# A change to a kernel

A Trainium2 kernel in raw Bass. Each change is traced through the code before it is run; then its result is given, and at the end why.

## The inputs

The reference program's inputs, by name, type and shape:

~~~text
x: float32 [12500, 256]
src: int32 [200000]
dst: int32 [200000]
L0_gnn_eps: float32 [1]
L0_gnn_W1: float32 [256, 512]
L0_gnn_b1: float32 [512]
L0_gnn_W2: float32 [512, 256]
L0_gnn_b2: float32 [256]
L0_gnn_gamma: float32 [256]
L0_gnn_beta: float32 [256]
L0_ffn_gate_w: float32 [256, 8]
L0_ffn_gate_b: float32 [8]
L0_ffn_w1: float32 [8, 256, 1024]
L0_ffn_b1: float32 [8, 1024]
L0_ffn_w2: float32 [8, 1024, 256]
L0_ffn_b2: float32 [8, 256]
~~~

## The kernel

This version passes the check below. Parts that the changes do not touch are left out, as marked.

~~~python
from contextlib import ExitStack
from dataclasses import dataclass
import numpy as np
import concourse.bass as bass
from concourse import mybir
ALU = mybir.AluOpType
ACT = mybir.ActivationFunctionType
AX = mybir.AxisListType
RMAX = bass.bass_isa.ReduceOp.max
F32 = mybir.dt.float32
F16 = mybir.dt.float16
I32 = mybir.dt.int32
P = 128
N = 12500
D = 256
NE = 200000
NX = 8
F = 1024
CAP = -(-5 * N // (4 * NX))
DK = D // P
H1 = 2 * D
H1C = H1 // P
FC = F // P
QT = 4
QN = QT * P
NQ = -(-N // QN)
NB = NQ * QT
ET = -(-NE // P)
EFULL = NE // P
# ... lines 30 to 36 stand in the diff
FIRST = tuple(sum(sum(tiles) for tiles in UNIT_TILES[:u]) for u in range(NU + 1))
HT = FIRST[NU]
PHASES = []
GROUP_OF = []
_tile = _group = 0
for _end, _g in GROUPS:
    PHASES.append((_tile, _end - _tile, _g, _group))
    GROUP_OF += [_group + i // _g for i in range(_end - _tile)]
    _group += (_end - _tile) // _g
    _tile = _end
HG = _group
SINGLE = 40 * RG
NG = -(-(ET - HT) // GT)
NIT = -(-NG // RG)
EP = HT + NG * GT
PT = 4
NP = EP // PT
PAD_DST = NB * P - QN + 255
HI = 98
KEY = HI * TW
OH = KEY + P
CW = P + 8
XK = 4
SLOTS = QN * -(-CAP // QN)
SG = SLOTS // QN
ROW = D + 12
R5 = 5
X_SCALE, W_SCALE, MID_SCALE = 2.0 ** 10, 2.0 ** 8, 2.0 ** 4
EPS = 1e-5
SKIP = float(1 << 24)
assert NQ % R5 == 0 and D == 2 * P and PAD_DST >= N
assert EP % PT == 0 and HT % PT == 0 and HI * P >= N and KEY <= 2 * D
MIX = 4
PIECES = 2
TILES, MIXED = {}, {}
_at, _tile = 0, 0
for _u, _all in enumerate(UNIT_TILES):
    for _n in _all:
        TILES[_at] = range(_tile, _tile + _n)
        _tile += _n
        _at += 1
    for _i in range(MIX):
# ... lines 79 to 91 stand in the diff
for _g in range(NG):
    if not BOUNDS or closed_before(_g) != BOUNDS[-1][2]:
        BOUNDS.append([_g, _g + 1, closed_before(_g)])
    BOUNDS[-1][1] = _g + 1
CONSTS = 6 + len(BOUNDS)
IDLE = NB - 2 + P * P
def walk(engine, stages, count, ring):
    def step(s):
        for stage, lag in stages:
            if 0 <= s - lag < count:
                stage(s - lag, (s - lag) % ring, (s - lag) // ring)
    for s in range(ring):
        step(s)
    with engine.Fori(1, count // ring - 1) as it:
        for j in range(ring):
            for stage, lag in stages:
                stage(it * ring + j - lag, (j - lag) % ring, it if j >= lag else it - 1)
    for s in range(count - ring, count + max(lag for _, lag in stages)):
        step(s)
def wait_count(engine, sem, value, register, step=1):
    if isinstance(value, int):
        engine.wait_ge(sem, value)
    else:
        engine.wait_ge(sem, register)
        engine.reg_add(register, register, step)
def counter(engine, name, start):
    register = engine.alloc_register(name)
    engine.reg_mov(register, start)
    return register
def at(q, n=1):
    return bass.ds(q * n, n)
def kernel_program(nc, x, src, dst, src_tail, dst_tail, eps, W1, b1, W2, b2, gamma, beta, gate_w, gate_b,
                   w1, xb1, w2, xb2, out):
    table = nc.dram_tensor("table", (P, NB, 2 * D), F16, kind="Internal").ap()
    rows_of = nc.dram_tensor("rows_of", (P, EP), I32, kind="Internal").ap()
    targets = nc.dram_tensor("targets", (P, EP), I32, kind="Internal").ap()
    buf = nc.dram_tensor("slot_rows", (NX * SLOTS, ROW), F32, kind="Internal").ap()
    with ExitStack() as whole:
        def keep(name, shape, dt):
            return whole.enter_context(nc.sbuf_tensor(name, shape, dt))
        ident = keep("ident", [P, P], F32)
        epsc = keep("epsc", [P, 1], F32)
        w1f = keep("w1f", [P, DK, F], F32)
        w2f = keep("w2f", [P, FC, D], F32)
        b1f = keep("b1f", [P, FC], F32)
        with ExitStack() as gnn:
            def hold(name, shape, dt):
                return gnn.enter_context(nc.sbuf_tensor(name, shape, dt))
            nodes = hold("nodes", [P, NQ, QT * D], F32)
            stats = hold("stats", [P, DK, NQ * 6], F32)
            gam = hold("gam", [P, DK], F32)
            bet = hold("bet", [P, DK], F32)
            with ExitStack() as edges:
                def lend(name, shape, dt):
                    return edges.enter_context(nc.sbuf_tensor(name, shape, dt))
                plan = Plan(
                    cold=lend("cold", [P, NG * GT], F32), key=lend("key", [P, HT], F32), low=lend("low", [P, HT], F32),
                    words=lend("words", [P, NG], I32), cols=lend("cols", [P, HG], I32),
                    unit=lend("unit", [P, NU], I32), least=lend("least", [P, NG], F32),
                    above=lend("above", [P, NG], F32), below=lend("below", [P, NG], F32),
                    upper=lend("upper", [P, NU], F32), lower=lend("lower", [P, NU], F32),
                    general=lend("general", [P, 1], I32), base=lend("base", [P, NB], F32),
                    iota=lend("iota", [P, KEY], F16), ring=lend("ring", [P, 2 * P], F16),
                    selfs=lend("selfs", [P, 1], F32), counts=lend("counts", [P, HI, CW], F16))
                W1s = lend("W1s", [P, DK, H1], F32)
                W2s = lend("W2s", [P, H1C, D], F32)
                b1s = lend("b1s", [P, H1C], F32)
                b2s = lend("b2s", [P, DK], F32)
                stage_norm(nc, x, src, dst, src_tail, dst_tail, eps, W1, b1, W2, b2, gamma, beta, table, rows_of,
                           targets, ident, epsc, nodes, plan, w1f, w2f, W1s, W2s, b1s, b2s, gam, bet)
                stage_edges(nc, table, rows_of, targets, buf, ident, nodes, plan, stats, w1f, w2f, W1, W2, W1s, W2s, b1s,
                            b2s)
            stage_route(nc, x, gate_w, gate_b, buf, out, ident, epsc, nodes, stats, gam, bet, w1, xb1, w2,
                        w1f, w2f, b1f)
        stage_experts(nc, buf, w1, xb1, w2, xb2, out, ident, w1f, w2f, b1f)
@dataclass
class Plan:
    cold: object
    key: object
    low: object
# ... lines 172 to 187 left out
def stage_norm(nc, x, src, dst, src_tail, dst_tail, eps, W1, b1, W2, b2, gamma, beta, table, rows_of, targets,
               ident, epsc, nodes, plan, w1f, w2f, W1s, W2s, b1s, b2s, gam, bet):
    with ExitStack() as ctx:
# ... lines 191 to 221 left out
        WRONGS = (HT - 1, HG, HT - 16, NG, NU, 1, SINGLE)
# ... lines 223 to 238 left out
        with nc.Block() as block_:
            @block_.sync
            def _(sp):
                def load(q, j, rnd):
                    if not (isinstance(rnd, int) and rnd == 0):
                        sp.wait_ge(s_xn, q - R5 + 1)
                    if isinstance(q, int) and q == NQ - 1:
                        sp.dma_start(xin[:, j, 0, :], x[q * QN:q * QN + P, :]).then_inc(s_x[j], 16)
                        sp.dma_start(xin[0:N - q * QN - P, j, 1, :], x[q * QN + P:N, :]).then_inc(s_x[j], 16)
                    else:
                        sp.dma_start(xin[:, j, :, :],
                                     x[at(q, QN), :].rearrange("(t p) d -> p t d", p=P)).then_inc(s_x[j], 16)
# ... lines 251 to 263 left out
                for it in range(1, NQ // R5 - 1):
                    for j in range(R5):
                        store(it * R5 + j - R5, j, it - 1)
                        load(it * R5 + j, j, it)
# ... lines 268 to 271 left out
                for q in range(NQ - R5, NQ):
                    store(q - R5, q % R5, q // R5 - 1)
                    load(q, q % R5, q // R5)
                for q in range(NQ - R5, NQ):
                    store(q, q % R5, q // R5)
                for j in range(R5):
                    sp.wait_ge(s_tab[j], 16 * (NQ // R5))
                sp.wait_ge(s_kept, 32)
            @block_.gpsimd
            def _(pool):
# ... lines 282 to 305 left out
            def _(act):
# ... lines 307 to 326 left out
                walk(act, [(std, 0), (parts, 1)], NQ, R5)
                act.wait_ge(s_w, 64)
            @block_.vector
            def _(dve):
# ... lines 331 to 342 left out
                def stat(q, j, rnd):
                    if isinstance(q, int) and q == NQ - 1:
# ... lines 345 to 390 left out
                def windows():
# ... lines 392 to 412 left out
                    also(nc.vector.scalar_tensor_tensor(out=wrong[6], in0=block8[:, 1, 0:SINGLE], scalar=-float(P - 4),
                                                        in1=block8[:, 0, 0:SINGLE], op0=ALU.add, op1=ALU.add))
# ... lines 415 to 470 left out
                def ranges(q, j, rnd):
# ... lines 472 to 477 left out
                    if q == NQ - R5:
                        windows()
                    if q == NQ - R5 + 1:
                        words()
                    if q == NQ - R5 + 2:
                        columns()
                walk(dve, [(stat, 0), (norm, 1), (low, 2), (ranges, 0)], NQ, R5)
                dve.wait_ge(s_rng, link[0])
def stage_edges(nc, table, rows_of, targets, buf, ident, nodes, plan, stats, w1f, w2f, W1, W2, W1s, W2s, b1s,
                b2s):
    with ExitStack() as ctx:
# ... lines 489 to 495 left out
        BANKS = 4
        LAST = P * -(-(N - (NQ - 1) * QN) // P)
# ... lines 498 to 500 left out
        OWN = NQ // 2
# ... lines 502 to 508 left out
        hT = sb("e_hT", [P, DK, QN], F32)
        hrow = hT[:, :, :].rearrange("p k (t d) -> p (k t) d", d=D)
        mid = sb("e_mid", [P, H1C, QN], F32)
# ... lines 512 to 518 left out
        up = psum("e_up", [P, 2, QN], F32)
# ... lines 520 to 524 left out
        s_hot, s_rel, s_sum, s_add, s_flush = sem("e_hot_s"), sem("e_rel_s"), sem("e_sum"), sem("e_add"), sem("e_flush")
        s_hrow, s_turn, s_hT, s_up, s_mid, s_down, s_h2 = (
            sem("e_hrow_s"), sem("e_turn"), sem("e_hT_s"), sem("e_up_s"), sem("e_mid_s"), sem("e_down_s"),
# ... lines 528 to 535 left out
        def block_no(number):
            return at(nc.s_assert_within(number, 0, NB - 1, skip_runtime_bounds_check_because="stage_norm makes it"))
        def group_no(number):
            return at(nc.s_assert_within(number, 0, NG - 1, skip_runtime_bounds_check_because="an iteration's group"))
# ... lines 540 to 545 left out
        def quads_at(n, r):
            return [q for q in ORDER[:-1] if AT[q] == (n, r)]
# ... lines 548 to 562 left out
        with nc.Block() as block:
            @block.sync
            def _(sp):
# ... lines 566 to 596 left out
            def _(pool):
# ... lines 598 to 620 left out
                with pool.Fori(0, SINGLE // RG):
# ... lines 622 to 627 left out
                with pool.Fori(0, NG // RG - SINGLE // RG - 1):
# ... lines 629 to 634 left out
                for r in range(NG % RG):
                    pool.wait_ge(s_idx[r], 16 * (NG // RG) + 16)
                    pool.wait_ge(s_free, NG - NG % RG + r + 1 - RG - SINGLE)
                    gather(r)
            @block.tensor
            def _(pe):
                turn = counter(pe, "turn", 1)
# ... lines 642 to 644 left out
                with pe.If(general_rounds(pe) > 0):
                    with pe.Fori(0, general_rounds(pe)) as g:
                        first, end_ = block_range(pe, pe.value_load(ranges_of[0:1, at(g)], min_val=0, max_val=1 << 14))
                        pe.wait_ge(s_pgot, g * (16 * PT) + 16 * PT)
                        with pe.Fori(first, end_):
                            pe.wait_ge(s_phot, turn)
                            pe.wait_ge(s_padd, turn)
                            pe.reg_add(turn, turn, 1)
# ... lines 653 to 658 left out
                        pe.wait_ge(s_psum, pe.snap(pe.snap(turn) - 1))
                        pe.sem_inc(s_pfree, 1)
                    pe.reg_mov(turn, 1)
# ... lines 662 to 664 left out
                def gathered_once(number):
# ... lines 666 to 668 left out
                    pe.wait_ge(s_add, number + 1)
# ... lines 670 to 675 left out
                def gathered(n, r):
# ... lines 677 to 680 left out
                    with pe.Fori(0, left):
                        place = pe.snap(turn) % 2
                        pe.wait_ge(s_hot, turn)
                        pe.wait_ge(s_add, turn)
                        pe.reg_add(turn, turn, 1)
# ... lines 686 to 691 left out
                    pe.wait_ge(s_sum, turn)
                    pe.sem_inc(s_free, 1)
                def count(t):
                    group = GROUP_OF[t]
                    pe.wait_ge(s_tall, t + 1)
                    nc.tensor.matmul(tally[:, group % BANKS, 0:KEY], tall[:, t % OR, KEY:OH], tall[:, t % OR, 0:KEY],
                                     start=(t == GROUP_OF.index(group)), stop=(group not in GROUP_OF[t + 1:])
# ... lines 699 to 708 left out
                def quad(q, width=QN):
                    k = ORDER.index(q)
                    if k > 0:
                        pe.wait_ge(s_h2, k * DK)
                    pe.wait_ge(s_hrow, k + 1)
                    for c in range(DK):
                        for t in range(QT):
                            ins = nc.tensor.transpose(up[:, c, t * P:(t + 1) * P],
                                                      hrow[:, t, c * P:(c + 1) * P], ident[:, :])
                    ins.then_inc(s_turn, 1)
                    pe.wait_ge(s_hT, k + 1)
                    for c in range(H1C):
                        if c >= 2:
                            pe.wait_ge(s_mid, k * H1C + (c - 1))
                        for j in range(DK):
                            ins = nc.tensor.matmul(up[:, c % 2, 0:width], W1s[:, j, c * P:(c + 1) * P],
                                                   hT[:, j, 0:width], start=(j == 0), stop=(j == DK - 1))
                        ins.then_inc(s_up, 1)
                    pe.wait_ge(s_mid, k * H1C + H1C)
                    for c in range(DK):
                        for j in range(H1C):
                            ins = nc.tensor.matmul(up[:, c, 0:width], W2s[:, j, c * P:(c + 1) * P], mid[:, j, 0:width],
                                                   start=(j == 0), stop=(j == H1C - 1))
                    ins.then_inc(s_down, 1)
                pe.reg_mov(turn, SINGLE + 1)
                pe.wait_ge(s_w, 32)
                for n in range(NIT):
                    for r in range(RG):
                        for t in tiles_at(n, r):
                            count(t)
                        if n * RG + r < SINGLE:
# ... lines 740 to 744 left out
                        for q in quads_at(n, r):
                            quad(q)
                quad(NQ - 1, LAST)
            @block.scalar
            def _(act):
# ... lines 750 to 763 left out
                def quad(q, width=QN):
                    k = ORDER.index(q)
                    act.wait_ge(s_turn, k + 1)
                    nc.scalar.activation(hT[:, :, 0:width], up[:, :, 0:width], ACT.Identity).then_inc(s_hT, 1)
                    for c in range(H1C):
                        act.wait_ge(s_up, k * H1C + (c + 1))
                        nc.scalar.activation(mid[:, c, 0:width], up[:, c % 2, 0:width], ACT.Relu,
                                             bias=b1s[:, c:c + 1]).then_inc(s_mid, 1)
                    act.wait_ge(s_down, k + 1)
                    for c in range(DK):
                        nc.scalar.activation(nodes[:, q, c * QN:c * QN + width], up[:, c, 0:width], ACT.Identity,
                                             bias=b2s[:, c:c + 1]).then_inc(s_h2, 1)
                blank(0)
                for n in range(NIT):
                    if n in SPREAD and SPREAD[n] + 1 < NU:
                        blank(SPREAD[n] + 1)
                    for r in range(RG):
                        for q in quads_at(n, r):
                            quad(q)
                quad(NQ - 1, LAST)
            @block.vector
            def _(dve):
                turn = counter(dve, "turn", 1)
# ... lines 787 to 789 left out
                for q in range(OWN, NQ):
# ... lines 791 to 793 left out
                dve.wait_ge(s_own2, NQ - OWN)
                def one_hot(rows, number, place, tiles, s_made):
                    nc.vector.tensor_scalar(rel[:, place, 0:tiles], rows, plan.base[:, block_no(number)], None,
                                            ALU.subtract).then_inc(s_made, 1)
                    dve.wait_ge(s_made, turn)
# ... lines 799 to 807 left out
                with dve.If(general_rounds(dve) > 0):
                    with dve.Fori(0, general_rounds(dve)) as g:
# ... lines 810 to 813 left out
                        with dve.Fori(first, end_) as number:
                            one_hot(somef[:, :], dve.snap(number), 0, PT, s_prel).then_inc(s_phot, 1)
                            dve.wait_ge(s_psum, turn)
                            dve.wait_ge(s_padd, turn)
                            add_sums(0, dve.snap(number)).then_inc(s_padd, 1)
                            dve.reg_add(turn, turn, 1)
                    dve.wait_ge(s_padd, turn)
                    nc.vector.memset(sums[:, 0, 0:D], 0.0).then_inc(s_cleared, 1)
                    dve.wait_ge(s_cleared, 1)
                    dve.reg_mov(turn, 1)
                dve.sem_inc(s_sum, 1)
                dve.sem_inc(s_add, 1)
                dve.reg_mov(turn, SINGLE + 1)
                last_group = counter(dve, "last_group", SINGLE - 1)
                flushed = [0]
                def add_window(place, group):
                    for b, mask in ((0, plan.above), (1, plan.below)):
                        row = blocks_of[:, block_no(dve.snap(dve.snap(last) + b)), :].rearrange("p a d -> p (a d)")
                        ins = nc.vector.scalar_tensor_tensor(
                            out=row, in0=sums[:, place, 0:D], scalar=mask[:, group], in1=row,
                            op0=ALU.mult, op1=ALU.add)
                    return ins
                def gathered_once(number):
                    place = (number + 1) % 2
                    nc.vector.tensor_scalar(rel[:, place, :], plan.cold[:, number * GT:(number + 1) * GT],
                                            plan.least[:, at(number)], None, ALU.subtract).then_inc(s_rel, 1)
                    word = dve.value_load(plan.words[0:1, at(number)], min_val=0, max_val=1 << 21)
                    shift = dve.snap(dve.snap(word // P) % P)
                    dve.wait_ge(s_rel, number + 1)
                    for t in range(GT):
                        ins = nc.vector.tensor_scalar(hot[:, place, t, :], plan.ring[:, ring_at(shift)],
                                                      rel[:, place, t:t + 1], None, ALU.is_equal)
                    ins.then_inc(s_hot, 1)
                    dve.wait_ge(s_sum, number + 1)
                    dve.wait_ge(s_add, number + 1)
                    add_window(1 - place, at(max(number - 1, 0))).then_inc(s_add, 1)
                    dve.reg_mov(last, dve.snap(word % P))
                def gathered(n, r):
                    word = dve.value_load(plan.words[0:1, at(n * RG + r)], min_val=0, max_val=1 << 21)
                    block, windows = dve.snap(word % P), dve.snap(word // (P * P))
                    shift = dve.snap(dve.snap(word // P) % P)
                    group = dve.snap(n * RG + r) if not isinstance(n, int) else n * RG + r
                    with dve.Fori(0, windows) as window:
                        place = dve.snap(dve.snap(turn) % 2)
                        nc.vector.tensor_scalar(rel[:, place, :], plan.cold[:, at(n * RG + r, GT)],
                                                plan.least[:, at(n * RG + r)], plan.base[:, block_no(dve.snap(window))],
                                                ALU.subtract, ALU.subtract).then_inc(s_rel, 1)
                        dve.wait_ge(s_rel, turn)
                        for t in range(GT):
                            ins = nc.vector.tensor_scalar(hot[:, place, t, :], plan.ring[:, ring_at(shift)],
                                                          rel[:, place, t:t + 1], None, ALU.is_equal)
                        ins.then_inc(s_hot, 1)
                        dve.wait_ge(s_sum, turn)
                        dve.wait_ge(s_add, turn)
                        add_window(dve.snap(1 - place), group_no(dve.snap(last_group))).then_inc(s_add, 1)
                        dve.reg_mov(last, dve.snap(block + window))
                        dve.reg_mov(last_group, group)
                        dve.reg_add(turn, turn, 1)
                def then(ins):
                    flushed[0] += 1
                    ins.then_inc(s_spread, 1)
                    dve.wait_ge(s_spread, flushed[0])
                def one_hots(t):
                    dve.wait_ge(s_tile, t + 1)
                    nc.vector.tensor_scalar(tall[:, t % OR, 0:KEY], plan.iota[:, :], plan.key[:, t:t + 1], None,
                                            ALU.is_equal)
                    nc.vector.tensor_scalar(tall[:, t % OR, KEY:OH], plan.iota[:, 0:P], plan.low[:, t:t + 1], None,
                                            ALU.is_equal).then_inc(s_tall, 1)
                def count(group):
                    last_tile = len(GROUP_OF) - 1 - GROUP_OF[::-1].index(group)
                    column = dve.value_load(plan.cols[0:1, group:group + 1], min_val=0, max_val=P - 1)
                    dve.wait_ge(s_tile, OR + last_tile + 1)
                    if group > 0:
                        dve.wait_ge(s_count, group)
                    place = counts[:, :, bass.ds(column, TW)]
                    nc.vector.tensor_tensor(place, place, tally[:, group % BANKS, 0:KEY].rearrange("p (k d) -> p k d", d=TW),
                                            ALU.add).then_inc(s_count, 1)
                def counted(t):
                    one_hots(t)
                    unit = max(u for u in range(NU) if FIRST[u] <= t)
                    if t == FIRST[unit] or GROUP_OF[t - 1] != GROUP_OF[t]:
                        group = GROUP_OF[t] - (BANKS - 1)
                        if group == GROUP_OF[FIRST[unit]]:
                            dve.wait_ge(s_blank, (unit + 1) * COUNT_ZEROS)
                        if group >= GROUP_OF[FIRST[unit]]:
                            count(group)
                def fold(u):
                    for group in range(GROUP_OF[FIRST[u + 1] - 1] - (BANKS - 2), GROUP_OF[FIRST[u + 1] - 1] + 1):
                        count(group)
                    dve.wait_ge(s_count, GROUP_OF[FIRST[u + 1] - 1] + 1)
                    wide = counts[:, :, 0:CW - P]
                    nc.vector.tensor_tensor(wide, wide, counts[:, :, P:CW], ALU.add).then_inc(s_fold, 1)
                def spread(u, turns):
                    first = dve.snap(dve.value_load(plan.unit[0:1, u:u + 1], min_val=0, max_val=N) // P)
                    dve.wait_ge(s_used, (u + 1) * (MIX * RG * PIECES + 1) + 2)
                    dve.wait_ge(s_add, turns)
                    for half in range(2):
                        for b, mask in ((0, plan.upper), (1, plan.lower)):
                            row = blocks_of[:, block_no(dve.snap(first + b)), :].rearrange("p a d -> p (a d)")
                            ins = nc.vector.scalar_tensor_tensor(
                                out=row, in0=tally[:, BANKS - 1, half * D:(half + 1) * D], scalar=mask[:, u:u + 1], in1=row,
                                op0=ALU.mult, op1=ALU.add)
                            then(ins)
                def measure(q, width=QN):
# ... lines 918 to 927 stand in the diff
                    if n in MIXED and MIXED[n][1] == 0:
                        fold(MIXED[n][0])
                    for r in range(RG):
                        for t in tiles_at(n, r):
                            counted(t)
                        if n * RG + r < SINGLE:
                            gathered_once(n * RG + r)
                        elif n * RG + r < NG:
                            gathered(n, r)
# ... lines 937 to 947 stand in the diff
    sp.dma_start(w2f[:, :, :], w2[at(e), :, :].rearrange("a (k p) d -> p (a k) d", p=P)).then_inc(signal, 16)
    with nc.allow_non_contiguous_dma(reason="small vector"):
        sp.dma_start(b1f[:, :], xb1[at(e), :].rearrange("a (c p) -> p (a c)", p=P)).then_inc(signal, 16)
def stage_route(nc, x, gate_w, gate_b, buf, out, ident, epsc, nodes, stats, gam, bet, w1, xb1, w2, w1f, w2f, b1f):
    with ExitStack() as ctx:
        def sb(name, shape, dt):
            return ctx.enter_context(nc.sbuf_tensor(name, shape, dt))
        def psum(name, shape, dt):
            return ctx.enter_context(nc.psum_tensor(name, shape, dt))
        def sem(name):
            return ctx.enter_context(nc.semaphore(name))
        bnv = sb("r_bnv", [P, DK, 2], F32)
        bns = sb("r_bns", [P, DK], F32)
        bnr = sb("r_bnr", [P, DK], F32)
        scale = sb("r_scale", [P, DK], F32)
        ms = sb("r_ms", [P, DK], F32)
        shift = sb("r_shift", [P, DK], F32)
        gw = sb("r_gw", [P, DK, NX], F32)
        gb = sb("r_gb", [P, NX], F32)
        gwh = sb("r_gwh", [P, DK, NX], F16)
        gwl = sb("r_gwl", [P, DK, NX], F16)
        ones = sb("r_ones", [P, P], F16)
        tri = sb("r_tri", [P, P], F16)
        rev = sb("r_rev", [P, NX], F32)
        node1 = sb("r_node1", [P, NB], F32)
        xin = sb("r_xin", [P, R5, QT, D], F32)
        row = sb("r_row", [P, R5, QT, ROW], F32)
        hbn = sb("r_hbn", [P, DK, QN], F32)
        xn = sb("r_xn", [P, QT, D], F32)
        xTh = sb("r_xTh", [P, DK, QN], F16)
        xTl = sb("r_xTl", [P, DK, QN], F16)
        st = sb("r_st", [P, R5, QT, 6], F32)
        mv = sb("r_mv", [P, R5, QT, 2], F32)
        sd = sb("r_sd", [P, R5, QT], F32)
        lg = sb("r_lg", [P, QT, NX], F32)
        mx = sb("r_mx", [P, QT], F32)
        cand = sb("r_cand", [P, QT, NX], F32)
        best = sb("r_best", [P, QT], F32)
        hot = sb("r_hot", [P, QT, NX], F16)
        more = sb("r_more", [P, NX], F32)
        seen = sb("r_seen", [P, R5, NX], F16)
        mine = sb("r_mine", [P, QT, NX], F32)
        pos = sb("r_pos", [P, QT], F32)
        slot = sb("r_slot", [P, QT], F32)
        over = sb("r_over", [P, QT], F32)
        slot2 = sb("r_slot2", [P, QT], F32)
        pad = sb("r_pad", [P, NB], F32)
        offset = sb("r_offset", [P, NB], F32)
        slots = sb("r_slots", [P, R5, QT], I32)
        turned = psum("r_turned", [P, QT, D], F32)
        back = psum("r_back", [P, DK, QN], F32)
        logit = psum("r_logit", [P, QT, NX], F32)
        count = psum("r_count", [P, QT, NX], F32)
        s_gw, s_const, s_tri, s_rows, s_bn = sem("r_gw_s"), sem("r_const"), sem("r_tri_s"), sem("r_rows"), sem("r_bn")
        s_bnsd, s_gwh, s_gwl, s_xlo, s_ones, s_offset = (
            sem("r_bnsd"), sem("r_gwh_s"), sem("r_gwl_s"), sem("r_xlo"), sem("r_ones_s"), sem("r_offset_s"))
        s_w = sem("r_w")
        s_x = [sem(f"r_x{j}") for j in range(R5)]
        s_out = [sem(f"r_out{j}") for j in range(R5)]
        s_scat = [sem(f"r_scat{j}") for j in range(R5)]
        s_hbn, s_turn, s_x2, s_var, s_std, s_rstd, s_xn, s_back, s_xT, s_logit = (
            sem("r_hbn_s"), sem("r_turn"), sem("r_x2_s"), sem("r_var"), sem("r_std"), sem("r_rstd"), sem("r_xn_s"),
            sem("r_back_s"), sem("r_xT_s"), sem("r_logit_s"))
        s_stat, s_hotv, s_hot, s_count, s_slotv, s_slot, s_node = (
            sem("r_stat"), sem("r_hotv"), sem("r_hot_s"), sem("r_count_s"), sem("r_slotv"), sem("r_slot_s"),
            sem("r_node_s"))
        with nc.Block() as block:
            @block.sync
            def _(sp):
                sp.dma_start(gw[:, :, :], gate_w.rearrange("(k p) e -> p k e", p=P)).then_inc(s_gw, 16)
                sp.dma_start(gb[:, :], gate_b.unsqueeze(0).broadcast_to((P, NX))).then_inc(s_gw, 16)
                def load(q, j, rnd):
                    if not (isinstance(rnd, int) and rnd == 0):
                        sp.wait_ge(s_x2, q - R5 + 1)
                    if isinstance(q, int) and q == NQ - 1:
                        sp.dma_start(xin[:, j, 0, :], x[q * QN:q * QN + P, :]).then_inc(s_x[j], 16)
                        sp.dma_start(xin[0:N - q * QN - P, j, 1, :], x[q * QN + P:N, :]).then_inc(s_x[j], 16)
                    else:
                        sp.dma_start(xin[:, j, :, :],
                                     x[at(q, QN), :].rearrange("(t p) d -> p t d", p=P)).then_inc(s_x[j], 16)
                def store(q, j, rnd):
                    sp.wait_ge(s_x2, q + 1)
                    if isinstance(q, int) and q == NQ - 1:
                        sp.dma_start(out[q * QN:q * QN + P, :], row[:, j, 0, 0:D]).then_inc(s_out[j], 16)
                        sp.dma_start(out[q * QN + P:N, :], row[0:N - q * QN - P, j, 1, 0:D]).then_inc(s_out[j], 16)
                    else:
                        sp.dma_start(out[at(q, QN), :].rearrange("(t p) d -> p t d", p=P),
                                     row[:, j, :, 0:D]).then_inc(s_out[j], 16)
                walk(sp, [(load, 0), (store, 3)], NQ, R5)
                load_expert(sp, nc, w1, xb1, w2, w1f, w2f, b1f, 0, s_w)
                sp.wait_ge(s_w, 48)
                for j in range(R5):
                    sp.wait_ge(s_out[j], 16 * (NQ // R5) + (16 if j == (NQ - 1) % R5 else 0))
            @block.gpsimd
            def _(pool):
# ... lines 1043 to 1060 left out
                for q in range(NQ):
                    scatter(q, q % R5)
                for j in range(R5):
                    pool.wait_ge(s_scat[j], 16 * QT * (NQ // R5))
            @block.tensor
            def _(pe):
                def turn(q, j, rnd):
# ... lines 1068 to 1108 left out
                walk(pe, [(turn, 1), (counts, 4), (gate, 3), (turn_back, 2)], NQ, R5)
            @block.scalar
            def _(act):
# ... lines 1112 to 1116 left out
                def norm(q, j, rnd):
                    if not (isinstance(q, int) and q == 0):
                        act.wait_ge(s_turn, q)
                    for k in range(DK):
                        ins = nc.scalar.activation(
                            hbn[:, k, :], nodes[:, at(q), k * QN:(k + 1) * QN].rearrange("p a b -> p (a b)"),
# ... lines 1123 to 1140 left out
                walk(act, [(columns, 3), (rows, 2), (norm, 0), (std, 1)], NQ, R5)
            @block.vector
            def _(dve):
# ... lines 1144 to 1167 left out
                def add(q, j, rnd):
                    dve.wait_ge(s_turn, q + 1)
                    if isinstance(q, int) and q == NQ - 1:
# ... lines 1171 to 1274 left out
                walk(dve, [(low_columns, 3), (add, 1), (route, 3), (norm, 1)], NQ, R5)
                last_slots(NQ - 1, (NQ - 1) % R5)
def stage_experts(nc, buf, w1, xb1, w2, xb2, out, ident, w1f, w2f, b1f):
    with ExitStack() as ctx:
# ... lines 1279 to 1297 left out
        xTh = sb("x_xTh", [P, 2, DK, QN], F16)
        xTl = sb("x_xTl", [P, 2, DK, QN], F16)
        midf = sb("x_midf", [P, MB, QN], F32)
        midh = sb("x_midh", [P, 2, FC, QN], F16)
        midl = sb("x_midl", [P, 2, FC, QN], F16)
# ... lines 1303 to 1317 left out
        turned = psum("x_turned", [P, DK, QN], F32)
        up = psum("x_up", [P, MB, QN], F32)
# ... lines 1320 to 1350 left out
        with nc.Block() as block:
            @block.sync
            def _(sp):
# ... lines 1354 to 1367 left out
                def load(s, j, rnd):
                    if not (isinstance(s, int) and s < RW):
                        sp.wait_ge(s_res, s - RW + 1)
                    sp.dma_start(row[:, j, :, :],
                                 buf[at(s, QN), :].rearrange("(t p) d -> p t d", p=P)).then_inc(s_row[j], 16)
# ... lines 1373 to 1378 left out
            def _(pool):
# ... lines 1380 to 1408 left out
            def _(pe):
# ... lines 1410 to 1412 left out
                def turn(s, j, rnd):
# ... lines 1414 to 1460 left out
                walk(pe, [(take, 0), (turn, 0), (product_up, 1), (product_down, 2)], NS, R8)
            @block.scalar
            def _(act):
# ... lines 1464 to 1511 left out
            def _(dve):
# ... lines 1513 to 1597 left out
def kernel(x, src, dst, L0_gnn_eps, L0_gnn_W1, L0_gnn_b1, L0_gnn_W2, L0_gnn_b2, L0_gnn_gamma, L0_gnn_beta,
# ... lines 1599 to 1614 left out
    for name, a in arrays.items():
# ... lines 1616 to 1621 left out
~~~

## The check

Each version is built for the chip and then run in the instruction-level simulator with its race detector on. The run must end, and the outputs must be finite and agree with the reference within bounds. A version can fail by a data race, a semaphore race, a deadlock, NaN or inf, wrong values, a read of memory that it has not written, or a refusal by the build. The simulator fills memory that was never written with NaN and refuses most reads of bytes that still belong to an earlier tile. The race detector takes semaphore waits and drains, with what follows from them, as order. Queue order serves between TensorE's matmuls and transposes, except in the row-tile case below; on another engine it does not order a compute instruction's write after an earlier compute instruction's read, whatever the distance. It also counts as data races, when nothing orders them, two engines on one PSUM bank and 32-partition quadrant, reads included; two matmuls from different row tiles of one tiling mode into one bank and quadrant; and two Pool instructions in which different Q7 cores both read or both write the same 16 partitions, the cores being counted from each operand's start partition. A wait on an engine's compute instruction covers its earlier compute instructions. Most reads of SBUF or PSUM bytes last written under another tensor's name are refused, padding included.

## Change 1, to the kernel above

~~~diff
--- before.py
+++ after.py
@@ -30,7 +30,7 @@
 ETAIL = NE - EFULL * P
 GT = 8
 RG = 3
-UNIT_TILES = ((24, 24, 24, 24, 16, 16, 16), (8,) * 8, (8,) * 6, (8,) * 5, (8,) * 4)
+UNIT_TILES = ((24, 24, 24, 24, 16, 16, 16), (14, 14, 12, 12, 12), (12,) * 4, (10,) * 4, (11, 11, 10))
 GROUPS = ((96, 4), (168, 2), (328, 1))
 NU = len(UNIT_TILES)
 TW = 5
@@ -79,13 +79,13 @@
         MIXED[_at + _i] = (_u, _i)
     _at += MIX
 SPREAD = {n + 1: u for n, (u, i) in MIXED.items() if i == MIX - 1}
-AT = {2: (10, 2), 3: (14, 2), 4: (17, 2), 5: (19, 2), 6: (22, 2), 7: (24, 2), 8: (27, 2), 9: (29, 2), 10: (31, 2),
-      11: (33, 2), 12: (35, 2), 13: (36, 2), 14: (38, 2), 15: (40, 2), 16: (41, 2), 17: (43, 2), 18: (45, 2),
-      19: (46, 2), 20: (48, 2), 21: (49, 2), 0: (50, 0), 22: (50, 2), 1: (51, 0), 23: (51, 2)}
+AT = {2: (9, 2), 3: (13, 1), 4: (16, 1), 5: (19, 1), 6: (21, 2), 7: (24, 0), 8: (26, 1), 9: (28, 2), 10: (30, 2),
+      11: (32, 2), 12: (34, 1), 13: (36, 0), 14: (38, 0), 15: (39, 2), 16: (41, 0), 17: (42, 2), 0: (43, 1),
+      18: (44, 1), 19: (45, 2), 1: (46, 1), 20: (47, 0), 21: (48, 1), 22: (49, 2), 23: (51, 0)}
 ORDER = sorted(AT, key=lambda q: AT[q]) + [NQ - 1]
 assert sorted(ORDER) == list(range(NQ)) and PIECES * RG * MIX * XK == HI - HI % XK
 def closed_before(group):
-    return max([0] + [QN * (q + 1) for q, (it, _) in AT.items() if it <= group // RG])
+    return max([0] + [QN * (q + 1) for q, (it, r) in AT.items() if it * RG + r <= group])
 assert _at <= NIT and _tile == HT and max(SPREAD) <= min(AT[0], AT[1])[0]
 HOT_END = QN * 2
 BOUNDS = []
@@ -918,10 +918,11 @@
                     dve.wait_ge(s_h2, ORDER.index(q) * DK + DK)
                     for c in range(DK):
                         nc.vector.bn_stats(stats[:, c, q * 6:q * 6 + 6], nodes[:, q, c * QN:c * QN + width])
-                def quad(q):
+                def quad(q, turns):
                     k = ORDER.index(q)
                     if k > 0:
                         measure(ORDER[k - 1])
+                    dve.wait_ge(s_add, turns)
                     nc.vector.tensor_scalar(hrow.rearrange("p t d -> p (t d)"), nodes[:, q, :], 1.0, None,
                                             ALU.mult).then_inc(s_hrow, 1)
                 for n in range(NIT):
@@ -937,11 +938,11 @@
                         if n in SPREAD and r == 0:
                             spread(SPREAD[n], n * RG + 2 if n * RG < SINGLE else turn)
                         for q in quads_at(n, r):
-                            quad(q)
+                            quad(q, n * RG + r + 2 if n * RG < SINGLE else turn)
                 dve.wait_ge(s_sum, turn)
                 dve.wait_ge(s_add, turn)
                 then(add_window(dve.snap(dve.snap(dve.snap(turn) + 1) % 2), group_no(dve.snap(last_group))))
-                quad(NQ - 1)
+                quad(NQ - 1, turn)
                 measure(NQ - 1, N - (NQ - 1) * QN)
 def load_expert(sp, nc, w1, xb1, w2, w1f, w2f, b1f, e, signal):
     sp.dma_start(w1f[:, :, :], w1[at(e), :, :].rearrange("a (k p) f -> p (a k) f", p=P)).then_inc(signal, 16)
~~~

### Trace

1. The hunks in order.
   - Hunk 1: `UNIT_TILES` for units 1 to 4 becomes (14,14,12,12,12), (12,)*4, (10,)*4, (11,11,10). It feeds `TILES`, `MIXED`, `SPREAD`, `FIRST` and the placement of tally banks.
   - Hunk 2: `AT` moves quads, several to r = 0 or 1. `closed_before` goes from per-iteration to per-group, which touches `BOUNDS` and `CONSTS`.
   - Hunk 3: DVE `quad` gains `turns` and `dve.wait_ge(s_add, turns)` between `measure` and the write of `hrow`.
   - Hunk 4: the two callers pass the value.

2. Totals. Unit 1 sums to 64, unit 2 to 48, unit 3 to 40 and unit 4 to 32, and unit 0 stays at 144. `FIRST` is therefore still 0, 144, 208, 256, 296, 328, and HT = 328. NG = ceil(1235/8) = 155 and NIT = 52. No tensor shape moves with HT, HG or NG.

3. Schedule.
   - Unit 0: tiles at n = 0..6, mixed 7..10, spread 11.
   - Unit 1: tiles 11..15, mixed 16..19, spread 20.
   - Unit 2: tiles 20..23, mixed 24..27, spread 28.
   - Unit 3: tiles 28..31, mixed 32..35, spread 36.
   - Unit 4: tiles 36..38, mixed 39..42, spread 43.

   The final `_at` is 43 ≤ 52. max(SPREAD) = 43 and min(AT[0], AT[1])[0] = 43, so the assert holds. Quad 0 at (43, 1) follows the last spread at r = 0, and `then` waits for each spread write. This closes.

4. Are the bounds still consistent? Quads 2 to 23 have ascending group indices 29, 40, 49, 58, 65, 72, 79, 86, 92, 98, 103, 108, 114, 119, 125, 133, 136, 141, 145, 148, 153, with 17 at 128 in between. That gives 22 changes plus the initial 0, so 23 bounds, the same number as before. Quads 0 and 1 never raise the maximum. `CONSTS` is unchanged. The code that decides between the fast and the general path is left out.

5. Does quad q read `nodes` before an add into it lands? `gathered_once(number)` adds group number-1 and raises `s_add` to number+2, since `dve.sem_inc(s_add, 1)` starts it at 1. At quad 2 (n = 9, r = 2, number 29) the new wait is 9*3+2+2 = 31, which is exactly number+2. Group 29 itself is added later, and `closed_before(29)` = 1536 keeps it out of quads 0 to 2. For n ≥ 40, `s_add` is 121 after the single rounds, `turn` starts at 121 and both rise once per window. `wait_ge(s_add, turn)` is then met by increments already issued. At (43, 1) and (51, 0) the same rule serves. The tail `quad(NQ - 1, turn)` comes after the same wait. No deadlock arises here, and the read is ordered after the add.

6. PE, ACT and DVE all visit quads through `quads_at(n, r)` and `ORDER`, so the quad order 2..17, 0, 18, 19, 1, 20..23 is common. The thresholds k+1 and k*H1C agree with it. This closes.

7. Tally banks under the new tile counts. Tiles 0..95 form 24 groups of 4, tiles 96..167 form 36 groups of 2, and later tiles are one group each. The first groups of units 1 to 4 are 48, 100, 148 and 188, all 0 mod 4. Each unit thus starts in bank 0, and its fourth group lands in bank 3 = `BANKS - 1`. `spread` reads that same bank: `in0=tally[:, BANKS - 1, half * D:(half + 1) * D]`.

8. Can a count of the next unit reach bank 3 before `spread` has read it? DVE order within (n, r) is `counted(t)` for all tiles, then the gather, then `spread` when r == 0. In PE `count(t)` the only wait before the matmul is `pe.wait_ge(s_tall, t + 1)`. That is sound for the ordinary ring: `one_hots` of group g+1 is issued after `count(g-3)`. It says nothing of `spread`, which comes after the tiles of its r = 0. Safety needs the r = 0 share of a spread iteration to hold fewer than four groups.

9. By unit, assuming an even three-way split (`tiles_at` is left out, so this is the one unseen premise).
   - Old code, 8 tiles: r = 0 holds at most 3, banks 0 to 2. Bank 3 is untouched.
   - n = 11, 14 tiles: 4 or 5 tiles, 144..148, groups 48, 49, 50. Clear.
   - n = 20, 12 tiles: 4 tiles, 208..211, groups 100..103. Tile 211 is in group 103, and 103 % 4 = 3.
   - n = 28, 10 tiles, and n = 36, 11 tiles: 3 or 4 depending on rounding.

   Twelve tiles over three slots give four at any rounding, so n = 20 is the deciding case.

10. Does another wait order the two at n = 20? DVE issues `one_hots(211)`, which raises `s_tall` to 212. PE may then run the matmul of tile 211 with start=True into tally bank 3, columns 0:490. DVE goes on:
    - `count(100)` waits `s_tile` for OR + 209, which names tile 208 and not 211.
    - `gathered_once(60)` waits `s_sum` ≥ 61, which is group 59's product, issued by PE before tile 211.
    - `spread(1, 62)` waits `s_used` ≥ 52, raised by mixing, and `s_add` ≥ 62, raised by DVE.

    None of them covers the matmul of tile 211, and PE does not wait for the spread. The matmul write and the spread's PSUM read share bank 3 and all quadrants with no order. The Trainium skill (PSUM) says TensorE writing and VectorE reading one bank and quadrant at once is a collision, to be guarded by bank. If the matmul goes first, the mixed sums of unit 1 are also overwritten.

11. Could it be a deadlock first? At tile 211, DVE `counted` reaches group 100 and waits `s_blank` for unit 2 before its gather. `blank(2)` is issued by ACT at the start of n = 20, and presumably needs unit 1's mixing finished. The PE branch after the gathers has five omitted lines, room for the two gather calls and a mix, with mixing in n = 16..19. If mixing ends by n = 19, ACT can proceed and no cycle forms. The body of `blank` is left out, so this stays secondary.

12. The new `s_add` waits and the group-level bounds hold up. The larger unit-2 portion, however, pushes a fourth one-tile group into bank 3 ahead of the spread that still reads it. The fault ranked first is the unordered PE write against the DVE read of tally bank 3 at n = 20. Wrong values would follow from the same overlap, and a hang through `blank` ranks below. The forecast is a data race, subject to the unseen split in `tiles_at`.

Verdict before the run: it fails with a data race (chance of passing: 24 in 100).

### Result

The version passed the check. It also gave the right result on a Trainium2 chip.

## Why change 1 passed

A near version failed with a data race:

~~~text
RaceCondition: Single-core race (core 0)
READ(nodes) without proper synchronization with prior op WRITE(nodes) which is DVE instruction #2946, but this READ is only synchronized with DVE instructions through #2937.
[cut]
~~~

From that version to this one:

~~~diff
--- before.py
+++ after.py
@@ -919,8 +919,9 @@
                     for c in range(DK):
                         nc.vector.bn_stats(stats[:, c, q * 6:q * 6 + 6], nodes[:, q, c * QN:c * QN + width])
-                def quad(q):
+                def quad(q, turns):
                     k = ORDER.index(q)
                     if k > 0:
                         measure(ORDER[k - 1])
+                    dve.wait_ge(s_add, turns)
                     nc.vector.tensor_scalar(hrow.rearrange("p t d -> p (t d)"), nodes[:, q, :], 1.0, None,
                                             ALU.mult).then_inc(s_hrow, 1)
@@ -938,9 +939,9 @@
                             spread(SPREAD[n], n * RG + 2 if n * RG < SINGLE else turn)
                         for q in quads_at(n, r):
-                            quad(q)
+                            quad(q, n * RG + r + 2 if n * RG < SINGLE else turn)
                 dve.wait_ge(s_sum, turn)
                 dve.wait_ge(s_add, turn)
                 then(add_window(dve.snap(dve.snap(dve.snap(turn) + 1) % 2), group_no(dve.snap(last_group))))
-                quad(NQ - 1)
+                quad(NQ - 1, turn)
                 measure(NQ - 1, N - (NQ - 1) * QN)
 def load_expert(sp, nc, w1, xb1, w2, w1f, w2f, b1f, e, signal):
~~~

The tightest place is the read of `nodes[:, q, :]` in `quad`. The new `closed_before` closes a quad's rows from group `it * RG + r` on. Quad 2 at (9, 2) closes at group 29, so group 28 may still add into it. `gathered_once(29)` adds group 28 through `add_window(1 - place, at(max(number - 1, 0))).then_inc(s_add, 1)`, just before the quad on the same engine. That call waits only for `s_add` 30, before its own add raises it to 31.

The new line waits 9*3+2+2 = 31, exactly that increment. From n = 40 `turn` equals the count reached, 121 at the start.

The near version differs only in lacking this wait and the argument. Its message names a DVE `WRITE(nodes)` #2946 with the read synchronized through #2937; the pair is likely a last window add and the `hrow` read. The deciding rule, from the check's text and the message, is that a DVE read after a DVE write of the same bytes needs a semaphore wait or a drain between them. The Trainium skill also says that the DRAIN does not make a same-engine read-after-write safe.

The earlier kernel closed by iteration: at (n, 2) the last add allowed was group 3n-1, issued in `gathered_once(3n)`, and `dve.wait_ge(s_add, number + 1)` of the next gather covered it.

The trace in hindsight. Steps 9, 10 and 12 went wrong. Step 9's "Twelve tiles over three slots give four at any rounding" assumed that `tiles_at` splits evenly, and step 10 took `s_used` to be "raised by mixing". Neither is printed, so the printed code could leave the tally bank 3 question open but could not make it the forecast. The passing version shows no such race, and the hang of step 11 is absent too.

Step 5 had the real hazard and the right numbers, 31 at number 29. It did not set the new `closed_before` against the old one, which shows why the wait had become necessary. That comparison was available in hunks 2 and 3.

Step 4 also miscounts: quad 16 at (41, 0) is group 123, not 125; quad 19 at (45, 2) is 137, not 136; quad 22 at (49, 2) is 149, not 148. The 23 bounds still stand.

To carry over. When a bound on pending adds is tightened from iteration to group, find the last add still allowed before each read and check that a wait or an explicit drain covers that add, same engine included. A hazard that needs an unprinted split of work should stay open and not decide the forecast.
